# A change to a kernel

A Trainium2 kernel in raw Bass. Each change is traced through the code before it is run; then its result is given, and at the end why.

## The inputs

The reference program's inputs, by name, type and shape:

~~~text
L0_attn_x: float32 [4, 1024, 128]
L0_attn_time_decay: float32 [1, 1, 128]
L0_attn_time_first: float32 [1, 1, 128]
L0_attn_time_mix_k: float32 [1, 1, 128]
L0_attn_time_mix_v: float32 [1, 1, 128]
L0_attn_time_mix_r: float32 [1, 1, 128]
L0_attn_Wk: float32 [128, 128]
L0_attn_Wv: float32 [128, 128]
L0_attn_Wr: float32 [128, 128]
L0_attn_Wo: float32 [128, 128]
L0_ffn_w_gate: int32 [384, 128]
L0_ffn_w_up: int32 [384, 128]
L0_ffn_w_down: int32 [128, 384]
L1_attn_Wq: float32 [128, 128]
L1_attn_bq: float32 [128]
L1_attn_Wk: float32 [128, 128]
L1_attn_bk: float32 [128]
L1_attn_Wv: float32 [128, 128]
L1_attn_bv: float32 [128]
L1_attn_Wo: float32 [128, 128]
L1_attn_bo: float32 [128]
L1_ffn_ln_gamma: float32 [128]
L1_ffn_ln_beta: float32 [128]
L1_ffn_abel_w: float32 [128, 128]
L1_ffn_abel_b: float32 [128]
L1_ffn_moe_gate_w: float32 [128, 8]
L1_ffn_moe_gate_b: float32 [8]
L1_ffn_ew1: float32 [8, 128, 256]
L1_ffn_eb1: float32 [8, 256]
L1_ffn_ew2: float32 [8, 256, 128]
L1_ffn_eb2: float32 [8, 128]
L1_ffn_gens: float32 [3, 128, 128]
L1_ffn_gc_w: float32 [256, 1]
L1_ffn_gc_b: float32 [1]
~~~

## The kernel

This version passes the check below. Parts that the changes do not touch are left out, as marked.

~~~python
from contextlib import ExitStack
import concourse.bass as bass
from concourse import mybir
ALU = mybir.AluOpType
ACT = mybir.ActivationFunctionType
F32 = mybir.dt.float32
F16 = mybir.dt.float16
BF16 = mybir.dt.bfloat16
I32 = mybir.dt.int32
U32 = mybir.dt.uint32
AX = mybir.AxisListType
RMAX = bass.bass_isa.ReduceOp.max
P = 128
TILES = 4
CH = P * TILES
LN_EPS = 1e-5
FLOW_EPS = 1e-6
QSCALE = 1.0 / 127.0
WS = 64.0
TAYLOR = 10
SQUARINGS = 16
HEADS = 16
HD = P // HEADS
SKEW = 6
MM1_BANK = (0, 1, 2, 3, 4, 0, 1, 2, 3, 4, 0, 1, 2, 3, 4, 2)
FAR = -1e38
def bank_free(u):
    before = [v for v in range(u) if MM1_BANK[v] == MM1_BANK[u]]
    if before:
        return before[-1] + 1
    return 1 + max(v for v, b in enumerate(MM1_BANK) if b == MM1_BANK[u]) - len(MM1_BANK)
def after(eng, sem, count):
    if isinstance(count, int) and count <= 0:
        return
    eng.wait_ge(sem, count)
# ... lines 36 to 40 left out
    def __init__(self, eng, sem, per_chunk=0):
        self.eng, self.sem, self.per_chunk = eng, sem, per_chunk
        self.base = self.n = 0
    def at(self, chunk):
        self.base, self.n = self.per_chunk * chunk, 0
    def link(self, instruction, wait=None):
        instruction.then_inc(self.sem, 1)
        self.n += 1
        if wait:
            wait(self.eng, self.sem, self.base + self.n)
        else:
            self.eng.wait_ge(self.sem, self.base + self.n)
    def close(self):
        assert self.n == self.per_chunk, (self.n, self.per_chunk)
def pipeline(eng, first, chunks, step, led=False):
    if not led:
        step(first - 1, 1, True, False, False)
    step(first, 0, True, True, False)
    with eng.Fori(0, (chunks - 2) // 2) as m:
        step(2 * m + (first + 1), 1, True, True, True)
        step(2 * m + (first + 2), 0, True, True, True)
    step(first + chunks - 1, 1, False, True, True)
    step(first + chunks, 0, False, False, True)
def onward_pipeline(eng, first, chunks, step):
    step(first - 1, 1, True, False, False, True)
    step(first, 0, True, True, False, True)
    with eng.Fori(0, (chunks - 4) // 2) as m:
        step(2 * m + (first + 1), 1, True, True, True, True)
        step(2 * m + (first + 2), 0, True, True, True, True)
    step(first + chunks - 3, 1, True, True, True, True)
    step(first + chunks - 2, 0, True, True, True, False)
    step(first + chunks - 1, 1, False, True, True, False)
    step(first + chunks, 0, False, False, True, False)
def deep_pipeline(eng, first, chunks, step):
    step(first - 2, 0, True, False, False, False)
    step(first - 1, 1, True, True, False, False)
    step(first, 0, True, True, True, False)
    with eng.Fori(0, (chunks - 4) // 2) as m:
        step(2 * m + (first + 1), 1, True, True, True, True)
        step(2 * m + (first + 2), 0, True, True, True, True)
    step(first + chunks - 3, 1, True, True, True, True)
    step(first + chunks - 2, 0, False, True, True, True)
    step(first + chunks - 1, 1, False, False, True, True)
    step(first + chunks, 0, False, False, False, True)
class Arena:
    def __init__(self, whole):
        self.whole, self.used = whole, 0
# ... lines 88 to 102 left out
def macaron_kernel(nc, ins, out):
    B, T, C = ins["L0_attn_x"].shape
    TOK = B * T
    NCH = TOK // CH
    NT = TOK // P
    HB = ins["L0_ffn_w_gate"].shape[0] // P
    E, _, EH = ins["L1_ffn_ew1"].shape
    EB = EH // P
    NU = E * EB
    NROT = ins["L1_ffn_gens"].shape[0]
    assert C == P and T == 2 * CH and NCH % 2 == 0 and NU == 16 and HB == 3 and TAYLOR > NCH and SQUARINGS % 2 == 0
    ctx = ExitStack()
    with ctx:
        ctx.enter_context(nc.allow_non_contiguous_dma(reason="small vectors and permuted rows of weights"))
        def sb(name, shape, dt=F32):
            return ctx.enter_context(nc.sbuf_tensor(name, shape, dt))
        def sem(name):
            return ctx.enter_context(nc.semaphore(name))
        psum = ctx.enter_context(nc.psum_tensor("bank", [P, 8 * CH], F32))
        bank = [psum[:, i * CH:(i + 1) * CH] for i in range(8)]
        X = sb("X", [P, NT * P])
# ... lines 124 to 148 left out
        ebw = sb("ebw", [P, P])
# ... lines 150 to 181 left out
        Z = sb("Z", [P, 2, CH])
# ... lines 183 to 190 left out
        f0.hlo = a.take([2 * HB, CH], F16)
# ... lines 192 to 214 left out
        TM_WORDS = a.used
# ... lines 216 to 236 left out
        mo = Buffers()
        mo.xn = a.take([CH])
        mo.xhi = a.take([2, CH], F16)
        mo.xlo = a.take([2, CH], F16)
        mo.wB = a.take([2, E, CH])
        mo.hw = a.take([4, CH])
        mo.hhi = a.take([8, CH], F16)
        mo.hlo = a.take([8, CH], F16)
        mo.ab = a.take([2, CH])
        mo.dm = a.take([CH])
        mo.r = a.take([CH])
        mo.lgs = a.take([TILES, E])
        mo.top = a.take([TILES, E])
        mo.topi = a.take([TILES, E], U32)
        mo.topf = a.take([TILES, E])
        mo.dtop = a.take([TILES])
        mo.th = a.take([TILES])
        mo.eq = a.take([2, TILES, E])
        mo.sum = a.take([TILES, E])
        mo.diff = a.take([TILES, E])
        mo.wde = a.take([E, TILES])
        mo.wd = mo.wde.rearrange("p e t -> p t e")
# ... lines 259 to 286 left out
        mo.wT = a.take([2, CH])
        mo.wrow = a.take([2, P], parts=E * TILES)
# ... lines 289 to 330 left out
        LN = Semaphores()
# ... lines 332 to 337 left out
        FF = Semaphores()
# ... lines 339 to 346 left out
        FF.hhi = sem("ffn_hhi")
        FF.hlo = sem("ffn_hlo")
        FF.down_mm = sem("ffn_down_mm")
        FF.y = sem("ffn_y")
        FF.down = sem("ffn_down")
        TM = Semaphores()
# ... lines 353 to 373 left out
        MO = Semaphores()
        MO.z = sem("moe_z")
        MO.tr = sem("moe_tr")
        MO.x = sem("moe_x")
        MO.own = sem("moe_own")
        MO.xhi = sem("moe_xhi")
        MO.xlo = sem("moe_xlo")
        MO.xn = sem("moe_xn")
        MO.logits = sem("moe_logits")
        MO.dtop = sem("moe_dtop")
        MO.th = sem("moe_th")
        MO.wpair = sem("moe_wpair")
        MO.wpT = sem("moe_wpT")
        MO.wT = sem("moe_wT")
        MO.abel_mm = sem("moe_abel_mm")
        MO.abel = sem("moe_abel")
        MO.mm1 = sem("moe_mm1")
        MO.gelu = sem("moe_gelu")
        MO.wd = sem("moe_wd")
        MO.wback = sem("moe_wback")
        MO.wB = [sem(f"moe_wB{k}") for k in range(E // 2)]
        MO.hw = sem("moe_hw")
        MO.hhi = sem("moe_hhi")
        MO.hlo = sem("moe_hlo")
        MO.mm2 = sem("moe_mm2")
        MO.dm = sem("moe_dm")
        MO.gate = sem("moe_gate")
        MO.tg = sem("moe_tg")
        MO.zadd = sem("moe_zadd")
        MO.m = sem("moe_m")
        MO.r = sem("moe_r")
        MO.rT = sem("moe_rT")
        FL = Semaphores()
# ... lines 407 to 446 left out
        N_CONST = 9
        N_MOE = 11
        N_FLOW = 4 + 4 * 3
        STRIDED = (5, 6)
        LATE = {1: 1, 2: 2, 3: 2, 4: 2, 5: 1, 6: 2}
        FOLD = Buffers()
        FOLD.m, FOLD.turn, FOLD.small, FOLD.out, FOLD.row = 0, (1, 2, 3, 4), 6, (1, 2), 7
        CREDIT = 1
        def wait_apart(eng, sem, count, word=0):
            eng.wait_ge(sem, count)
            eng.memset(spare[:, word:word + 1], 0.0)
        def tile_of(c, t, number):
            return t * NCH + c if number in STRIDED else c * TILES + t
        def chunk_cols(view, chunks, number):
            if number in STRIDED:
                return view.rearrange("p (b n) -> p b n", b=TILES)[:, :, chunks]
            return view[:, chunks.start * TILES:chunks.stop * TILES]
# ... lines 464 to 501 left out
        stored = ctx.enter_context(nc.semaphore("stored"))
# ... lines 503 to 505 left out
        wrows = nc.dram_tensor("wrows", [2, E, CH], F32).ap()
# ... lines 507 to 510 left out
        def _(sp):
            sp.dma_start(sm.G, ins["L1_ffn_gens"].rearrange("r p c -> p r c")).then_inc(S0.w_gens, 16)
            for k, name in enumerate(("gate", "up")):
                sp.dma_start(sm.wi[:, k, :].rearrange("p (j d) -> p j d", d=P),
                             ins[f"L0_ffn_w_{name}"].rearrange("(j p) d -> p j d", p=P)).then_inc(S0.w_ffn0, 16)
            sp.dma_start(sm.wi[:, 2, :], ins["L0_ffn_w_down"]).then_inc(S0.w_ffn0, 16)
            sp.dma_start(X3[:, 0:TILES, :], x_tiles[:, 0:TILES, :]).then_inc(S0.x_first, 16)
            for k, name in enumerate(("Wk", "Wv", "Wr", "Wo")):
                sp.dma_start(sm.wa[:, k, :], ins[f"L0_attn_{name}"]).then_inc(S0.w_attn0, 16)
            for k, name in enumerate(("time_decay", "time_first", "time_mix_k", "time_mix_v", "time_mix_r")):
                sp.dma_start(tvec[:, k:k + 1], ins[f"L0_attn_{name}"].rearrange("a b c -> c (a b)"))\
                  .then_inc(S0.w_attn0, 16)
            for c in range(1, NCH):
                sp.dma_start(X3[:, c * TILES:(c + 1) * TILES, :], x_tiles[:, c * TILES:(c + 1) * TILES, :])\
                  .then_inc(S0.x_rest, 16)
            ew2_rows = ins["L1_ffn_ew2"].rearrange("e (j p) d -> p (e j) d", p=P)
            for half in (slice(0, NU // 2), slice(NU // 2, NU)):
                sp.dma_start(sm.ew2[:, half, :], ew2_rows[:, half, :]).then_inc(S0.w_ew2, 16)
            moe_loads = [
                (sm.ew1.rearrange("p (e j) n -> p e (j n)", j=EB), ins["L1_ffn_ew1"].rearrange("e c h -> c e h")),
                (sm.ab, ins["L1_ffn_abel_w"]),
                (sm.eb2, ins["L1_ffn_eb2"]),
                (gamma[:, :], ins["L1_ffn_ln_gamma"].rearrange("(c o) -> c o", o=1)),
                (beta[:, :], ins["L1_ffn_ln_beta"].rearrange("(c o) -> c o", o=1)),
                (abel_b[:, :], ins["L1_ffn_abel_b"].rearrange("(c o) -> c o", o=1)),
                (eb1[:, :], ins["L1_ffn_eb1"].rearrange("e (j p) -> p (e j)", p=P)),
                (gate_w[:, :], ins["L1_ffn_moe_gate_w"]),
                (gate_b[:, :], ins["L1_ffn_moe_gate_b"].rearrange("(o e) -> o e", o=1)),
                (gcw[:, :], ins["L1_ffn_gc_w"].rearrange("(a p) o -> p (a o)", p=P)),
                (gcb[:, :], ins["L1_ffn_gc_b"].rearrange("(o e) -> o e", o=1)),
            ]
            assert len(moe_loads) == N_MOE
            for dst, src in moe_loads:
                sp.dma_start(dst, src).then_inc(S0.w_moe, 16)
            for k, name in enumerate(("Wq", "Wk", "Wv", "Wo")):
                sp.dma_start(fw[:, k, :], ins[f"L1_attn_{name}"]).then_inc(S0.w_flow, 16)
            for k, name in enumerate(("bq", "bk", "bv", "bo")):
                for r in range(3):
                    sp.dma_start(sm.bias[r:r + 1, k * P:(k + 1) * P],
                                 ins[f"L1_attn_{name}"].rearrange("(o c) -> o c", o=1)).then_inc(S0.w_flow, 16)
            def routes(c):
                sp.wait_ge(MO.wT, c + 1)
                for k in range(E // 2):
                    after(sp, MO.wB[k], 16 * c)
                sp.dma_start(wrows[c % 2].rearrange("e (t k) -> (e t) k", k=P), mo.wrow[:, c % 2, :])\
                    .then_inc(MO.wd, 16)
                sp.wait_ge(MO.wd, 16 * (c + 1))
                after(sp, MO.hw, NU * (c - 1))
                for k in range(E // 2):
                    sp.dma_start(mo.wB[:, c % 2, 2 * k:2 * k + 2, :],
                                 wrows[c % 2, 2 * k:2 * k + 2, :].partition_broadcast(P)).then_inc(MO.wB[k], 16)
                sp.dma_start(mo.wT[0:E, c % 2, :], wrows[c % 2]).then_inc(MO.wback, 16)
            def store(c):
                sp.wait_ge(MO.x, c + (NCH + 1 + CREDIT))
                sp.dma_start(out_parts[:, :, c:c + 1, :], X4[:, :, c:c + 1, :]).then_inc(stored, 16)
            for c in range(NCH):
                routes(c)
            routes(NCH)
            for c in range(NCH):
                if c + 1 < NCH:
                    routes(NCH + c + 1)
                if c:
                    store(c - 1)
            store(NCH - 1)
            sp.wait_ge(stored, 16 * NCH)
        @block.gpsimd
        def _(pool):
            def setup():
                pool.memset(ident[:, :], 0.0).then_inc(S0.pool, 1)
                pool.memset(sm.ident3, 0.0).then_inc(S0.pool, 1)
                pool.wait_ge(S0.pool, 1)
                pool.affine_select(out=ident[:, :], in_=ident[:, :], compare_op=ALU.not_equal, fill=1.0, base=0,
                                   pattern=[[-1, P]], channel_multiplier=1).then_inc(S0.eye, 1)
                pool.wait_ge(S0.pool, 2)
                pool.affine_select(out=sm.ident3, in_=sm.ident3, compare_op=ALU.not_equal, fill=1.0, base=0,
                                   pattern=[[0, NROT], [-1, P]], channel_multiplier=1).then_inc(S0.eye, 1)
                pool.memset(neghalf[:, :], -0.5)
                pool.memset(eps[:, :], LN_EPS)
                pool.memset(blockones[:, :], 1.0).then_inc(S0.pool, 1)
                pool.memset(ebw[:, :], 0.0).then_inc(S0.consts, 1)
                pool.memset(ones[:, :], 1.0).then_inc(S0.consts, 1)
                pool.memset(ones3[:, :], 1.0).then_inc(S0.consts, 1)
                pool.memset(bias_rows[:, :, :], 0.0).then_inc(S0.consts, 1)
                pool.memset(until[:, :], 1.0).then_inc(S0.pool, 1)
                pool.memset(last_row[:, :], 1.0).then_inc(S0.pool, 1)
                pool.iota(place[:, :], [[P, NCH]], base=1, channel_multiplier=1,
                          allow_small_or_imprecise_dtypes=True).then_inc(S0.consts, 1)
                pool.iota(iota8[:, :, :], [[0, TILES], [1, E]], base=0, channel_multiplier=0,
# ... lines 599 to 638 left out
                def link(instruction):
                    norm_chain.link(instruction)
# ... lines 641 to 652 left out
            def keep_part(number, chunks):
                def link(instruction):
                    norm_chain.link(instruction)
                part = lambda whole: chunk_cols(whole[:, :], chunks, number if number in STRIDED else 0)
                link(pool.tensor_tensor(part(veps), part(var), part(eps), ALU.add))
                link(pool.tensor_tensor(part(rstd), part(veps), part(neghalf), ALU.pow))
                link(pool.tensor_tensor(part(nbias), part(nmean), part(rstd), ALU.mult))
                link(pool.tensor_scalar(part(keep), part(rstd), 0.5, 1.0, ALU.mult, ALU.add))
                link(pool.tensor_scalar(part(shift), part(nbias), 0.5, None, ALU.mult))
                pool.memset(pool_spare[:, :], 0.0).then_inc(LN.keep, 1)
            def low_fold(blocks):
                for g in blocks:
                    pool.wait_ge(S0.fhi, g + 1)
                    pool.tensor_tensor(ew2lo[:, TILES * g:TILES * g + TILES, :].rearrange("p a b -> p (a b)"),
                                       sm.blkT[:, g, :],
                                       ew2hi[:, TILES * g:TILES * g + TILES, :].rearrange("p a b -> p (a b)"),
                                       ALU.subtract).then_inc(S0.flo, 1)
            def ahead(S, first, number):
# ... lines 671 to 683 left out
                if number == 3:
                    pool.wait_ge(S0.small2, 1)
                    pool.memset(mo.wT, 0.0)
                    low_fold((2, 3))
            def ffn0(S, first, number):
                def step(i, p, lead, mid, lag):
                    if mid:
                        for j in range(HB if lead else HB - 1):
                            u = HB * p + j
                            pool.wait_ge(S.hhi, HB * i + j + 1)
                            pool.tensor_tensor(f0.hlo[:, u, :], f0.h[:, u % 2, :], f0.hhi[:, u, :],
                                               ALU.subtract).then_inc(S.hlo, 1)
                        if number == 3 and not lag:
                            low_fold((0, 1))
                pipeline(pool, first, NCH, step, led=number == 1)
# ... lines 699 to 719 left out
            def experts(S, first, number):
                def step(i, p, lead, mid, lag):
                    def low(u):
                        pool.wait_ge(S.hhi, NU * i + u + 1)
                        pool.tensor_tensor(mo.hlo[:, u % 8, :], mo.hw[:, u % 4, :], mo.hhi[:, u % 8, :],
                                           ALU.subtract).then_inc(S.hlo, 1)
                    for u in range(NU):
                        if mid:
                            low(u)
                pipeline(pool, first, NCH, step)
# ... lines 730 to 732 left out
                def key_value(c, b):
                    pool.wait_ge(S.kc, c + 1)
                    pool.wait_ge(S.v, c + 1)
                    after(pool, S.s, 2 * (TILES * (c - 1) + b) + 2)
                    key = fl.kc[:, c % 2, b * P:(b + 1) * P].rearrange("p (h o d) -> p h o d", d=HD, o=1)
                    value = fl.v[:, c % 3, b * P:(b + 1) * P].rearrange("p (h m o) -> p h m o", o=1, m=HD)
                    pool.tensor_tensor(fl.kv[:, b, :].rearrange("p (h m d) -> p h m d", d=HD, m=HD),
                                       key.to_broadcast([P, HEADS, HD, HD]), value.to_broadcast([P, HEADS, HD, HD]),
                                       ALU.mult).then_inc(S.kv, 1)
                def scaled(out, x, factor):
                    heads = factor.shape[1]
                    return pool.tensor_tensor(out.rearrange(by_head, d=HD), x.rearrange(by_head, d=HD),
                                              factor.rearrange("p (g o) -> p g o", o=1).to_broadcast([P, heads, HD]),
                                              ALU.mult)
# ... lines 747 to 768 left out
        def _(act):
            A = act.activation
# ... lines 771 to 794 left out
            def fold_a():
                act.wait_ge(S0.small, 1)
                A(sm.eb2T, bank[FOLD.m][:, 0:E], ACT.Copy).then_inc(S0.eb2T, 1)
                for g in range(NU // TILES):
                    act.wait_ge(S0.ft, g + 1)
                    A(sm.blkT[:, g, :], bank[FOLD.turn[g]][:, :], ACT.Copy).then_inc(S0.fT, 1)
                    if g == 0:
                        act.wait_ge(S0.mtp, 1)
                        A(sm.MT, bank[FOLD.m][:, 0:P], ACT.Copy).then_inc(S0.mt, 1)
                    if g == 1:
                        act.wait_ge(S0.mtp, 2)
                        A(sm.R, bank[FOLD.m][:, 0:P], ACT.Copy).then_inc(S0.mt, 1)
            def fold_b():
                for g in range(NU // TILES):
                    act.wait_ge(S0.fm, g + 1)
                    A(ew2hi[:, TILES * g:TILES * g + TILES, :].rearrange("p a b -> p (a b)"),
                      bank[FOLD.out[g % 2]][:, :], ACT.Copy, scale=WS)
                    A(sm.blkT[:, g, :], bank[FOLD.out[g % 2]][:, :], ACT.Copy, scale=WS).then_inc(S0.fhi, 1)
                act.wait_ge(S0.fm, NU // TILES + 1)
                act.wait_ge(S0.consts, N_CONST)
                A(ebw[0:E, :], bank[FOLD.small][0:E, P:2 * P], ACT.Copy, scale=WS).then_inc(S0.fhi, 1)
            def normalise(c, zp, sem, first, number, tiles=range(TILES)):
                scale, bias = (rr, nbias2) if number in (4, 6) else (rstd, nbias)
                parts = (1, 2, 3, 4) if number == 5 else (1, 2, 4)
                if tiles[0] == 0 and isinstance(c, int) and c < first + len(parts):
                    act.wait_ge(LN.rstd, 4 * (number - 1) + parts[c - first])
                for t in tiles:
                    tile = tile_of(c - first, t, number)
                    last = A(Z[:, zp, t * P:(t + 1) * P], X[:, bass.ds(tile * P, P)], ACT.Identity,
                             bias=bias[:, bass.ds(tile, 1)], scale=scale[:, bass.ds(tile, 1)])
                if tiles[-1] == TILES - 1:
                    last.then_inc(sem, 1)
            def ahead(S, first, number):
                if number > 1:
                    normalise(first, 0, S.z, first, number)
            def ffn0(S, first, number):
                def step(i, p, lead, mid, lag):
                    def low(j):
                        act.wait_ge(S.h, HB * i + j + 1)
                        A(f0.hhi[:, HB * p + j, :], f0.h[:, (HB * p + j) % 2, :], ACT.Copy).then_inc(S.hhi, 1)
# ... lines 835 to 862 left out
                    def decays(m):
                        act.wait_ge(S.d, 2 * (i + 1) + m + 1)
                        for k, sign in enumerate((-1.0, 1.0) if m == 0 else (1.0, -1.0)):
                            A(tm.rl[:, 2 * m + k, :], tm.d[:, m, :], ACT.Relu, scale=sign).then_inc(S.rl, 1)
                        act.wait_ge(S.rl, 4 * (i + 1) + 2 * m + 2)
                        if m:
                            after(act, S.n12, 2 * i)
                        A(tm.ex[:, 4 * n + 2 * m:4 * n + 2 * m + 2, :], tm.rl[:, 2 * m:2 * m + 2, :], ACT.Exp,
                          scale=-1.0).then_inc(S.ex, 1)
# ... lines 872 to 900 left out
                    def high(c, u):
                        act.wait_ge(S.hw, NU * c + u + 1)
                        after(act, S.mm2, NU * c + u - 7)
                        A(mo.hhi[:, u % 8, :], mo.hw[:, u % 4, :], ACT.Copy).then_inc(S.hhi, 1)
                    def copies(i):
                        act.wait_ge(S.tr, i + 2)
                        A(mo.xn, bank[6][:, :], ACT.Copy).then_inc(S.xn, 1)
                        A(mo.xhi[:, 1 - p, :], bank[6][:, :], ACT.Copy).then_inc(S.xhi, 1)
# ... lines 909 to 937 left out
                def turned_output(c):
                    act.wait_ge(S.oTp, c + 1)
                    after(act, S.out, c)
                    A(fl.oT, bank[4], ACT.Copy).then_inc(S.oT, 1)
                def gates(a):
                    act.wait_ge(S.qkp, a + 1)
                    after(act, S.qq, a - 1)
                    qk = fl.qk[:, a % 2, :].rearrange("p (s b c) -> p b s c", s=2, c=P)
                    for m in range(2):
                        A(qk[:, 2 * m:2 * m + 2, :, :], bank[1 + m].rearrange("p (b s c) -> p b s c", b=2, c=P),
                          ACT.Sigmoid).then_inc(S.sig, 1)
                def value_copy(a):
                    act.wait_ge(S.vp, a + 1)
                    after(act, S.kv, TILES * (a - 2))
                    after(act, S.bd, a - 2)
                    A(fl.v[:, a % 3, :], bank[0], ACT.Copy).then_inc(S.v, 1)
# ... lines 954 to 995 left out
        def _(dve):
            TS, TT, STT = dve.tensor_scalar, dve.tensor_tensor, dve.scalar_tensor_tensor
# ... lines 998 to 1010 left out
                def low(k):
                    dve.wait_ge(S0.f0hi, k + 1)
                    TT(f0lo[:, k, :], bank[k][:, 0:HB * P], f0hi[:, k, :], ALU.subtract).then_inc(S0.f0lo, 1)
# ... lines 1014 to 1064 left out
            def fold_a():
                small = bank[FOLD.row]
                dve.wait_ge(S0.small2, 1)
                dve.tensor_copy(gate_b4[:, :, :], small[:, 0:E].rearrange("p (o e) -> p o e", o=1)
                                .to_broadcast([P, TILES, E]))
                TS(gcbh[:, :], small[:, E:E + 1], 0.5, None, ALU.mult)
                TT(eb1[:, :], eb1[:, :], small[:, 2 * E:2 * E + NU], ALU.add)
                TT(abel_b[:, :], abel_b[:, :], small[:, 2 * E + NU:2 * E + NU + 1], ALU.add).then_inc(S0.flo, 1)
            def tile_stats(c, number=0):
                for t in range(TILES):
                    tile = tile_of(c, t, number)
                    last = dve.bn_stats(stats[:, bass.ds(tile, 1), :], X[:, bass.ds(tile * P, P)])
                last.then_inc(LN.bn, 1)
            norm_chain = Chain(dve, LN.dve)
            def variances(number, last):
                split = NCH - LATE[number]
                chunks = slice(split, NCH) if last else slice(1 if number == 1 else 0, split)
                dve.wait_ge(LN.bn, NCH * number - 1 - (0 if last else LATE[number]))
                variance_of(chunks, number if number == 6 else 0, LN.var, number in (4, 6))
# ... lines 1084 to 1100 left out
            def ahead(S, first, number):
                if number > 1:
                    variances(number, True)
            def add_to_x(c, first, in0, scalar, sem, number=0):
                xc = X[:, bass.ds((c - first) * CH, CH)]
                if number in STRIDED:
                    xc = X4[:, :, bass.ds(c - first, 1), :]
                    in0 = in0.rearrange("p (b n c) -> p b n c", b=TILES, n=1)
                STT(out=xc, in0=in0, scalar=scalar, in1=xc, op0=ALU.mult, op1=ALU.add).then_inc(sem, 1)
            def finish_x(c, first, in0, scalar, sem, count):
                add_to_x(c, first, in0, scalar, sem)
                wait_apart(dve, sem, count)
                tile_stats(c - first)
            def mixing_init():
                dve.memset(tm.XN[:, 0:1], 0.0)
                dve.memset(tm.PM[:, 0:1], FAR)
                dve.memset(tm.SA[:, 0:1], 0.0)
                dve.memset(tm.SB[:, 0:1], 0.0).then_inc(TM.init, 1)
            def ffn0(S, first, number):
                if first == 0:
                    dve.memset(spare[:, 1:2], 0.0).then_inc(S.x, CREDIT)
                def step(i, p, lead, mid, lag):
                    if mid:
                        for j in range(HB):
# ... lines 1125 to 1129 left out
                            dve.wait_ge(S.sg, HB * i + j + 1)
                            after(dve, S.hlo, HB * i + j - 1)
                            STT(out=f0.h[:, u, :], in0=bank[3 + u][:, :], scalar=QSCALE, in1=f0.sg[:, u, :],
                                op0=ALU.mult, op1=ALU.mult).then_inc(S.h, 1)
                            if not lead and j == 1:
                                variances(number + 1, False)
                    if lead and not mid:
                        dve.wait_ge(S.xhi, i + 2)
                        TT(f0.xlo[:, 1 - p, :], bank[0][:, :], f0.xhi[:, 1 - p, :], ALU.subtract)\
                            .then_inc(S.xlo, 1)
                    if lag:
                        dve.wait_ge(S.down, i)
                        add_to_x(i - 1, first, bank[7][:, :], 0.5 * QSCALE, S.x)
                        if mid and not lead:
                            u = HB * p + HB - 1
                            dve.wait_ge(S.hhi, HB * i + HB)
                            dve.wait_ge(S.hlo, HB * i + HB - 1)
                            TT(f0.hlo[:, u, :], f0.h[:, u % 2, :], f0.hhi[:, u, :], ALU.subtract).then_inc(S.hlo, 1)
                        if not mid and number == 1:
                            mixing_init()
# ... lines 1150 to 1152 left out
            def mixing(S, first, number):
# ... lines 1154 to 1156 left out
                def step(i, p, far, lead, mid, lag):
# ... lines 1158 to 1195 left out
                    if lag and mid and not lead:
                        variances(number + 1, False)
                    if lag:
                        dve.wait_ge(S.out, i)
                        finish_x(i - 1, first, bank[7][:, :], -1.0, S.x, i + CREDIT)
                deep_pipeline(dve, first, NCH, step)
            def experts(S, first, number):
# ... lines 1203 to 1205 left out
                ZADD = (8, 11, 12, 14)
                def step(i, p, lead, mid, lag):
                    if lag and not mid and number < 6:
                        variances(number + 1, False)
                    n = 1 - p
                    for u in range(NU):
                        if lag and u == 3:
                            dve.wait_ge(S.mm2, NU * i)
                            dve.wait_ge(S.abel, i)
                            STT(out=mo.dm, in0=bank[5][:, :], scalar=0.5 / WS, in1=mo.ab[:, n, :],
                                op0=ALU.mult, op1=ALU.subtract).then_inc(S.dm, 1)
                        if mid:
                            dve.wait_ge(S.gelu, NU * i + u + 1)
                            if u % (2 * EB) == 0:
                                dve.wait_ge(S.wB[u // (2 * EB)], 16 * i + 16)
                            after(dve, S.hlo, NU * i + u - 3)
                            TT(mo.hw[:, u % 4, :], bank[MM1_BANK[u]][:, :], mo.wB[:, p, u // EB, :], ALU.mult)\
                                .then_inc(S.hw, 1)
# ... lines 1224 to 1236 left out
                        if lead and u == 10:
                            dve.wait_ge(S.wpT, i + 2)
                            after(dve, S.wd, 16 * i)
                            dve.tensor_copy(mo.wrow[:, n, :], bank[7][0:E * TILES, 0:P]).then_inc(S.wT, 1)
                        if lag and u == 10:
                            dve.wait_ge(S.tg, i)
# ... lines 1243 to 1276 left out
                            if first == 0:
                                finish_x(i - 1, first, bank[6][:, :], 0.5, S.x, i + CREDIT)
                            else:
                                add_to_x(i - 1, first, bank[6][:, :], 0.5, S.x, number)
                pipeline(dve, first, NCH, step)
            def flow(S, first, number):
                G = TILES * HEADS
                def turn(c, b):
                    for h in range(2):
                        n = 2 * (TILES * c + b) + h
                        dve.wait_ge(S.s, n + 1)
                        dve.wait_ge(S.qq, c + 1)
                        query = fl.qq[:, c % 2, b * P + h * P // 2:b * P + (h + 1) * P // 2]
                        query = query.rearrange("p (h o d) -> p h o d", d=HD, o=1)
                        TT(fl.prod[:, b % 2, h * CH:(h + 1) * CH].rearrange("p (h m d) -> p h m d", d=HD, m=HD),
                           bank[5 + h].rearrange("p (h m d) -> p h m d", d=HD, m=HD),
                           query.to_broadcast([P, HEADS // 2, HD, HD]), ALU.mult).then_inc(S.prod, 1)
                    dve.wait_ge(S.prod, 2 * (TILES * c + b) + 2)
                    after(dve, S.oTp, c - 1)
                    dve.tensor_reduce(fl.o1[:, c % 2, b * P:(b + 1) * P],
                                      fl.prod[:, b % 2, :].rearrange("p (x d) -> p x d", d=HD), AX.X, ALU.add)\
                        .then_inc(S.o1, 1)
                def row_dots(count, x, cum, out, sem_pr, sem):
                    STT(out=fl.pr, in0=x, scalar=FLOW_EPS, in1=cum, op0=ALU.add, op1=ALU.mult).then_inc(sem_pr, 1)
                    dve.wait_ge(sem_pr, count)
                    dve.tensor_reduce(out, fl.pr.rearrange("p (g d) -> p g d", d=HD), AX.X, ALU.add)\
                        .then_inc(sem, 1)
                def leave(c):
                    dve.wait_ge(S.out, c + 1)
                    add_to_x(c, first, bank[1 if c == NCH - 1 else 0], 1.0, S.x, number)
                    wait_apart(dve, S.x, c + 1)
                    tile_stats(c, number)
                dve.wait_ge(S0.place, 1)
                for i in range(-1, NCH + 1):
                    a, b, c = i + 1, i, i - 1
                    now = 0 <= b < NCH
                    if b == NCH:
                        variances(number + 1, False)
                    if 0 <= c:
                        turn(c, 0)
                        turn(c, 1)
                    if 1 <= c < NCH - 1:
                        leave(c - 1)
                    if now:
                        dve.wait_ge(S.c2, b + 1)
                        row_dots(b + 1, fl.qk[:, b % 2, :], psum[:, 3 * CH:5 * CH], fl.con, S.pr2, S.con)
                    if 0 <= c and b != NCH - 1:
                        turn(c, 2)
                    if now:
                        dve.wait_ge(S.ccp, b + 1)
                        dve.reciprocal(fl.rc, bank[3][:, 0:G]).then_inc(S.rc, 1)
                        dve.wait_ge(S.rc, b + 1)
                        after(dve, S.kc, b)
                        STT(out=fl.comp, in0=fl.cs, scalar=place[:, b:b + 1], in1=fl.rc, op0=ALU.mult, op1=ALU.mult)\
                            .then_inc(S.comp, 1)
                        dve.wait_ge(S.sa, b + 1)
                        dve.wait_ge(S.r1, b + 1)
                        after(dve, S.qq, b)
                        TT(fl.f, fl.r1[:, 0:G], fl.sa, ALU.mult).then_inc(S.f, 1)
                    if b == NCH - 1:
                        turn(c, 2)
                    if now and b:
                        dve.wait_ge(S.bd, b)
                        after(dve, S.oTp, b - 1)
                        TT(fl.bdm[:, b % 2, :].rearrange("p (b x) -> p b x", b=TILES),
                           bank[7].rearrange("p (b x) -> p b x", b=TILES),
                           blockones[:, :].rearrange("p (o x) -> p o x", o=1).to_broadcast([P, TILES, P]), ALU.mult)\
                            .then_inc(S.bdm, 1)
                    if a < NCH:
                        dve.wait_ge(S.c1, a + 1)
                        row_dots(a + 1, fl.qk[:, a % 2, :], psum[:, CH:3 * CH], fl.den, S.pr, S.den1)
                    if 0 <= c:
                        turn(c, 3)
                    if a < NCH:
                        dve.wait_ge(S.den1, a + 1)
                        after(dve, S.f, a)
                        dve.reciprocal(fl.r1, fl.den).then_inc(S.r1, 1)
                        dve.wait_ge(S.r1, a + 1)
                        after(dve, S.w2, a)
                        TS(fl.rn, fl.r1, place[:, a:a + 1], None, ALU.mult).then_inc(S.rn, 1)
                leave(NCH - 2)
                leave(NCH - 1)
            setup()
            stages(dve, ffn0, mixing, experts, flow, ahead)
        @block.tensor
        def _(pe):
            mm, tr = pe.matmul, pe.transpose
            def three(dst, whi, wlo, xhi, xlo, start=True, stop=True):
                mm(dst, whi, xhi, start=start, stop=False, skip_group_check=True)
                mm(dst, whi, xlo, start=False, stop=False, skip_group_check=True)
                return mm(dst, wlo, xhi, start=False, stop=stop, skip_group_check=True)
            def setup():
                pe.wait_ge(S0.eye, 1)
# ... lines 1370 to 1374 left out
                for n in range(TAYLOR - 1):
                    for r in range(NROT):
                        pe.wait_ge(S0.rot, NROT * n + r + 1)
                        mm(bank[5 + r][:, 0:P], sm.GT[:, r, :], rot(r), start=True, stop=True).then_inc(S0.hp, 1)
                    if n < 3:
                        pe.wait_ge(S0.cast, 1)
# ... lines 1381 to 1391 left out
                for i in range(SQUARINGS):
                    for r in range(NROT):
                        pe.wait_ge(S0.pair if i else S0.gt, NROT * (i - 1) + r + 1 if i else r + 2)
                        mm(bank[5 + r][:, 0:P], rotT(r), rot(r), start=True, stop=True)
                        mm(bank[5 + r][:, P:2 * P], rot(r), rotT(r), start=True, stop=True).then_inc(S0.loop_pe, 1)
                    if i == 0:
                        pe.wait_ge(S0.f0lo, 1)
# ... lines 1399 to 1402 left out
            def fold_a():
# ... lines 1404 to 1406 left out
                for g in range(NU // TILES):
# ... lines 1408 to 1410 left out
                    if g == 0:
                        pe.wait_ge(S0.rots, NROT)
                        pe.wait_ge(S0.eb2T, 1)
                        mm(bank[FOLD.m][:, 0:P], rot(1), rotT(0), start=True, stop=True).then_inc(S0.mtp, 1)
                    if g == 1:
                        pe.wait_ge(S0.mt, 1)
                        mm(bank[FOLD.m][:, 0:P], sm.MT, rot(2), start=True, stop=True).then_inc(S0.mtp, 1)
            def fold_small():
                small = bank[FOLD.row]
                pe.wait_ge(S0.w_moe, 16 * N_MOE)
                pe.wait_ge(S0.folds, 2)
                mm(small[:, 0:E], ones[:, :], gate_b[:, :], start=True, stop=False, skip_group_check=True)
                mm(small[:, 0:E], beta_all[:, :], gate_w[:, :], start=False, stop=True, skip_group_check=True)
                mm(small[:, E:E + 1], ones[:, :], gcb[:, :], start=True, stop=True)
                for u in range(NU):
                    mm(small[:, 2 * E + u:2 * E + u + 1], sm.ew1[:, u, :], beta[:, 0:1], start=True, stop=True)
                mm(small[:, 2 * E + NU:2 * E + NU + 1], sm.ab, beta[:, 0:1], start=True, stop=True)\
                    .then_inc(S0.small2, 1)
            def fold_b():
                pe.wait_ge(S0.mt, 2)
                for g in range(NU // TILES):
                    pe.wait_ge(S0.fT, g + 1)
                    if g == 2:
                        keep_busy(10, FOLD.turn[2])
                    after(pe, S0.fhi, g - 1)
                    for n in range(TILES):
                        last = mm(bank[FOLD.out[g % 2]][:, n * P:(n + 1) * P], sm.blkT[:, g, n * P:(n + 1) * P],
                                  sm.R, start=True, stop=True)
                    last.then_inc(S0.fm, 1)
                mm(bank[FOLD.small][0:E, P:2 * P], sm.eb2T, sm.R, start=True, stop=True).then_inc(S0.fm, 1)
            def keep_busy(n, to):
                w = f0hi[:, :, :].rearrange("p a b -> p (a b)")
                for _ in range(n):
                    mm(bank[to][:, :], w[:, 0:P], w[:, P:P + CH], start=True, stop=True, skip_group_check=True)
            def turn_chunk(z, zp, sem_z, value, sem_out, to=0):
                pe.wait_ge(sem_z, value)
                for t in range(TILES):
                    last = tr(bank[to][:, t * P:(t + 1) * P], z[:, zp, t * P:(t + 1) * P], ident[:, :])
                last.then_inc(sem_out, 1)
            def ffn0(S, first, number):
                def step(i, p, lead, mid, lag):
                    for j in range(HB):
# ... lines 1453 to 1462 left out
                        if lag and j == 1:
                            for m in range(HB):
                                pe.wait_ge(S.hlo, HB * i + m + 1 - HB)
                                u = HB * (1 - p) + m
                                w = slice(m * P, (m + 1) * P)
                                last = three(bank[5][:, :], f0hi[:, 2, w], f0lo[:, 2, w], f0.hhi[:, u, :],
                                             f0.hlo[:, u, :], start=(m == 0), stop=(m == HB - 1))
                            last.then_inc(S.down_mm, 1)
                        if number == 1 and mid and not lag and j == 1:
# ... lines 1472 to 1484 left out
            def mixing(S, first, number):
                def step(i, p, far, lead, mid, lag):
# ... lines 1487 to 1495 left out
                        fold_small()
                    if lag:
                        pe.wait_ge(S.y, i)
                        after(pe, S.x, i - 1 + CREDIT)
                        for t in range(TILES):
                            tok = slice(t * P, (t + 1) * P)
                            last = mm(bank[7][:, tok], tm.y[:, 1 - p, tok], woT[:, :], start=True, stop=True)
                        last.then_inc(S.out, 1)
                    if mid and not lead:
                        fold_b()
                    if far:
                        o = p * CH
                        if not lead:
                            pe.wait_ge(S.init, 1)
                        pe.wait_ge(S.xn, i + 3)
                        for m in (0, 2, 1):
                            if mid and m == 0:
                                pe.wait_ge(S.d, 2 * (i + 1))
                            if mid and m == 2:
                                pe.wait_ge(S.sr, i + 1)
                            if mid and m == 1:
                                pe.wait_ge(S.e2v, i + 1)
                            to = bank[1 + 3 * p + m][:, :]
                            mm(to, wnow[:, m, :], tm.XN[:, o + 1:o + 1 + CH], start=True, stop=False)
                            mm(to, wlast[:, m, :], tm.XN[:, o:o + CH], start=False, stop=True).then_inc(S.kv, 1)
                    if lead and not far:
                        keep_busy(24, 0)
                deep_pipeline(pe, first, NCH, step)
            def experts(S, first, number):
                TAIL = {0: (10,), 1: (11, 12), 2: (13, 14), 3: (15,)}
                def step(i, p, lead, mid, lag):
                    n = 1 - p
                    def second(c, cp, u):
                        pe.wait_ge(S.hlo, NU * c + u + 1)
                        if u == 0:
                            after(pe, S.dm, c)
                            pe.wait_ge(S.wback, 16 * c + 16)
                            mm(bank[5][:, :], ebw[:, :], mo.wT[:, cp, :], start=True, stop=False,
                               skip_group_check=True)
                        three(bank[5][:, :], ew2hi[:, u, :], ew2lo[:, u, :], mo.hhi[:, u % 8, :],
                              mo.hlo[:, u % 8, :], start=False, stop=(u == NU - 1)).then_inc(S.mm2, 1)
                    for u in range(NU):
                        if mid:
                            if u == 0:
                                pe.wait_ge(S.xlo, i + 1)
                            if u == 5 and not lag:
                                keep_busy(8, 5)
                            after(pe, S.hw, NU * i + bank_free(u))
                            three(bank[MM1_BANK[u]][:, :], ew1hi[:, u, :], ew1lo[:, u, :], mo.xhi[:, p, :],
                                  mo.xlo[:, p, :]).then_inc(S.mm1, 1)
                        for v in TAIL.get(u, ()) if lag else ():
                            second(i - 1, n, v)
                        if mid and u >= SKEW:
                            second(i, p, u - SKEW)
                        if lead and u == 1:
                            after(pe, S.x, i)
                            turn_chunk(Z, n, S.z, i + 2, S.tr, 6)
                        if lag and u == 8:
                            pe.wait_ge(S.abel, i)
                            if lead:
                                pe.wait_ge(S.xlo, i + 2)
                            mm(bank[6][:, :], gate_ab[:, :], mo.ab[:, n, :], start=True, stop=False,
                               skip_group_check=True)
                            pe.wait_ge(S.dm, i)
                            mm(bank[6][:, :], gate_dm[:, :], mo.dm, start=False, stop=True,
                               skip_group_check=True).then_inc(S.gate, 1)
                        if lead and u == 3:
                            pe.wait_ge(S.xn, i + 2)
                            if mid:
                                pe.wait_ge(S.wT, i + 1)
                            elif number == 4:
                                pe.wait_ge(FF.x, 2 * NCH + CREDIT)
                            after(pe, S.abel, i)
                            for t in range(TILES):
                                last = mm(bank[7][:, t * E:(t + 1) * E], mo.xn[:, t * P:(t + 1) * P], gate_g[:, :],
                                          start=True, stop=True)
                            last.then_inc(S.logits, 1)
# ... lines 1573 to 1586 left out
                        if mid and u == 12:
                            if lead:
                                pe.wait_ge(S.wT, i + 2)
                            three(bank[7][:, :], abhi[:, :], ablo[:, :], mo.xhi[:, p, :], mo.xlo[:, p, :])\
                                .then_inc(S.abel_mm, 1)
                pipeline(pe, first, NCH, step)
            def flow(S, first, number):
                pe.wait_ge(S0.bias_rows, CH // (2 * P) + 2 * TILES)
                G = TILES * HEADS
                def tile(t):
                    return slice(t * P, (t + 1) * P)
                def add(dst, w, x, start, stop):
                    return mm(dst, w, x, start=start, stop=stop, skip_group_check=True)
                def states(c, b):
                    pe.wait_ge(S.kv, TILES * c + b + 1)
                    for h in range(2):
                        after(pe, S.prod, 2 * (TILES * c + b) + h - 1)
                        mm(bank[5 + h], until[:, :], fl.kv[:, b, h * CH:(h + 1) * CH], start=True, stop=True)\
                            .then_inc(S.s, 1)
                def carried(to, m, carry):
                    add(bank[to + m], last_row[:, :], carry[:, m * CH:(m + 1) * CH], True, False)
                def running(to, m, x):
                    return add(bank[to + m], until[:, :], x[:, (1 - m) * CH:(2 - m) * CH], False, True)
                def second_carry(b):
                    after(pe, S.snap2, b)
                    after(pe, S.qqT, b)
                    after(pe, S.oT, b - 1)
                    if b == 0:
                        pe.wait_ge(S.init, 2)
                    for m in range(2):
                        carried(3, m, fl.cum2)
                def second_sum(b):
                    pe.wait_ge(S.w2, b + 1)
                    for m in range(2):
                        last = running(3, m, fl.w2)
                    last.then_inc(S.c2, 1)
                def first_sum(a):
                    if a == 0:
                        pe.wait_ge(S.init, 2)
                    pe.wait_ge(S.sig, 2 * a + 1)
                    carried(1, 0, fl.cum1)
                    pe.wait_ge(S.sig, 2 * a + 2)
                    carried(1, 1, fl.cum1)
                    for m in range(2):
                        last = running(1, m, fl.qk[:, a % 2, :])
                    last.then_inc(S.c1, 1)
                def queries_keys(a):
                    pe.wait_ge(S.xT, a + 1)
                    for m in range(2):
                        add(bank[1 + m], ones3[:, :], bias_rows[:, 0, :], True, False)
                        for n in range(2):
                            last = add(bank[1 + m][:, 2 * P * n:2 * P * (n + 1)], fl.xT[:, tile(2 * m + n)],
                                       fw[:, 0:2, :].rearrange("p a b -> p (a b)"), False, n == 1)
                    last.then_inc(S.qkp, 1)
                def values(a):
                    after(pe, S.x, a - 2)
                    add(bank[0], ones3[:, :], bias_rows[:, 1, :], True, False)
                    for t in range(TILES):
                        last = add(bank[0][:, tile(t)], fl.xT[:, tile(t)], fw[:, 2, :], False, t == TILES - 1)
                    last.then_inc(S.vp, 1)
                def turned_output(c):
                    pe.wait_ge(S.o1, TILES * c + TILES)
                    pe.wait_ge(S.qqT, c + 1)
                    after(pe, S.bdm, c)
                    pe.wait_ge(S.pr2, min(c + 2, NCH))
                    pe.wait_ge(S.snap2, min(c + 2, NCH))
                    for t in range(TILES):
                        if c:
                            add(bank[4][:, tile(t)], fl.bdm[:, c % 2, tile(t)], fl.qqT[:, c % 2, tile(t)],
                                True, False)
                        last = add(bank[4][:, tile(t)], fl.o1[:, c % 2, tile(t)], ident[:, :], c == 0, True)
                    last.then_inc(S.oTp, 1)
                def project(c):
                    pe.wait_ge(S.oT, c + 1)
                    pe.wait_ge(S.v, min(c + 3, NCH))
                    to = bank[1 if c == NCH - 1 else 0]
                    add(to, ones3[:, :], bias_rows[:, 2, :], True, False)
                    for t in range(TILES):
                        last = add(to[:, tile(t)], fl.oT[:, tile(t)], fw[:, 3, :], False, t == TILES - 1)
                    last.then_inc(S.out, 1)
                for i in range(-1, NCH + 1):
# ... lines 1668 to 1699 left out
                    if now:
                        pe.wait_ge(S.cs, b + 1)
                        pe.wait_ge(S.snap2, b + 1)
                        last = mm(bank[3][:, 0:G], until[:, :], fl.cs, start=True, stop=(b == 0))
                        if b:
                            pe.wait_ge(S.snap3, b)
                            last = mm(bank[3][:, 0:G], last_row[:, :], fl.cum3, start=False, stop=True)
                        last.then_inc(S.ccp, 1)
                    if i == 0:
# ... lines 1709 to 1738 left out
_INS = ["L0_attn_x", "L0_attn_time_decay", "L0_attn_time_first", "L0_attn_time_mix_k", "L0_attn_time_mix_v",
# ... lines 1740 to 1744 left out
def kernel(**inputs):
# ... lines 1746 to 1751 left out
    for name in _INS:
        a = _np.ascontiguousarray(inputs[name])
        arrays[f"in_{name}_dram"] = a
        args[name] = nc.dram_tensor(f"in_{name}_dram", a.shape, _mybir.dt.from_np(a.dtype), kind="ExternalInput").ap()
    shape = tuple(inputs["L0_attn_x"].shape)
    out = nc.dram_tensor("out_0_dram", shape, _mybir.dt.float32, kind="ExternalOutput").ap()
# ... lines 1758 to 1761 left out
~~~

## The check

Each version is built for the chip and then run in the instruction-level simulator with its race detector on. The run must end, and the outputs must be finite and agree with the reference within bounds. A version can fail by a data race, a semaphore race, a deadlock, NaN or inf, wrong values, a read of memory that it has not written, or a refusal by the build. The simulator fills memory that was never written with NaN and refuses most reads of bytes that still belong to an earlier tile.

## Change 1, to the kernel above

~~~diff
--- before.py
+++ after.py
@@ -1310,8 +1310,6 @@
                 for i in range(-1, NCH + 1):
                     a, b, c = i + 1, i, i - 1
                     now = 0 <= b < NCH
-                    if b == NCH:
-                        variances(number + 1, False)
                     if 0 <= c:
                         turn(c, 0)
                         turn(c, 1)
@@ -1320,6 +1318,8 @@
                     if now:
                         dve.wait_ge(S.c2, b + 1)
                         row_dots(b + 1, fl.qk[:, b % 2, :], psum[:, 3 * CH:5 * CH], fl.con, S.pr2, S.con)
+                    if b == NCH - 1:
+                        variances(number + 1, False)
                     if 0 <= c and b != NCH - 1:
                         turn(c, 2)
                     if now:
@@ -1529,11 +1529,12 @@
                         pe.wait_ge(S.hlo, NU * c + u + 1)
                         if u == 0:
                             after(pe, S.dm, c)
+                        if u == NU // 2:
                             pe.wait_ge(S.wback, 16 * c + 16)
-                            mm(bank[5][:, :], ebw[:, :], mo.wT[:, cp, :], start=True, stop=False,
+                            mm(bank[5][:, :], ebw[:, :], mo.wT[:, cp, :], start=False, stop=False,
                                skip_group_check=True)
                         three(bank[5][:, :], ew2hi[:, u, :], ew2lo[:, u, :], mo.hhi[:, u % 8, :],
-                              mo.hlo[:, u % 8, :], start=False, stop=(u == NU - 1)).then_inc(S.mm2, 1)
+                              mo.hlo[:, u % 8, :], start=(u == 0), stop=(u == NU - 1)).then_inc(S.mm2, 1)
                     for u in range(NU):
                         if mid:
                             if u == 0:
~~~

### Trace

1. Hunks, in order.
   - DVE `flow`: `variances(number + 1, False)` leaves the head of trip i = NCH and goes after `row_dots(b + 1, ...)` in trip i = NCH-1. It touches LN.bn, LN.var, stats and the statistics columns.
   - PE `experts.second`: the seed matmul `ebw` x `mo.wT[:, cp, :]` into bank 5, with `pe.wait_ge(S.wback, 16 * c + 16)`, goes from u = 0 to u = 8 and becomes start=False.
   - The first `three` now has `start=(u == 0)`.

2. Variances: are enough statistics issued by then? `number == 4` sits in experts, so flow is number 5 and the call is for 6. It waits LN.bn >= 6·NCH - 1 - LATE[6] = 6·NCH - 3. Flow starts from 5·NCH - 1, so NCH-2 leaves are needed. `if 1 <= c < NCH - 1: leave(c - 1)` gives leave(NCH-3) at c = NCH-2, which is trip i = NCH-1 and above the new position. Leaves 0..NCH-3 are exactly NCH-2, so the wait is met by earlier DVE work.

3. Could the call overwrite statistics that stage 5 still reads? The preceding row_dots waits `S.c2 >= NCH`. That needs the last chunk's queries and keys, hence its xT and its ACT normalise. All normalise reads of rstd and nbias therefore precede it. The body of variance_of is left out and nothing is assumed of it.

4. Bank 5 arithmetic. At u = 0 the first `mm` of `three` has start=True. The Trainium skill's PSUM page says such a matmul clears the written bits of the whole 2 KiB bank over the quadrants it writes, and the output is all 512 columns and 128 partitions. Products u = 0..7 then set every bit, and the seed at u = 8 adds. Only u = 15 stops. `after(pe, S.dm, c)` stays at u = 0, so the previous chunk's read is finished first. `keep_busy(8, 5)` is at slot u = 5, before second(.., 0) at slot 6. The sum is the same apart from rounding order.

5. Is mo.wT overwritten before the later read? The write for c+2 follows `after(sp, MO.hw, NU * (c + 1))`. The seed is in second(c, 8), issued at slot 14, before mm1 of u = 15. Matmuls complete in program order by the skill's tensor engine page, and the last hw follows gelu 15 and that mm1. The read precedes the overwrite.

6. Does the moved wait still see only its own chunk's increments? `MO.wback` is one semaphore for all chunks: `sp.dma_start(mo.wT[0:E, c % 2, :], wrows[c % 2]).then_inc(MO.wback, 16)`. Routes(c+1) starts on `sp.wait_ge(MO.wT, c + 2)`, then waits wB[k] >= 16(c+1), wd >= 16(c+2) and hw >= 16c. None of these is the wback DMA of chunk c.

7. Run c = 0. DVE raises wT to 2 in step 0 at `if lead and u == 10`. PE itself waits for that at slot 12: `if lead: pe.wait_ge(S.wT, i + 2)`. The wback wait for 16 now comes at slot 14, after it. Once wT is 2, SP may run routes(1) and issue its wback DMA while PE has not passed `wait_ge(S.wback, 16)`.

8. Could the chunk 0 DMA be known complete by another road? SP holds back on the four wB semaphores with `after(sp, MO.wB[k], 16 * c)`, but never waits wback. DVE's hw needs wB, gelu and hlo, not wback. The skill's DMA page says that queue order does not order completion, and that with two DMAs in flight on one semaphore a later DMA's engine increments can fill an earlier count. So to the detector 16 can be reached by a mix of routes(0) and routes(1).

9. Why could the old place be closed? There the wback wait stood at slot 6. The transposes feeding wT are in left-out lines, but slot 12 waits on their result; if issued after slot 6, routes(1) depended on PE passing the wait. At slot 14 that ordering is impossible, whatever the unseen lines say. A middle chunk repeats it with 16c+16 whenever lead is set.

10. Ranking: variances, bank 5 accumulation and mo.wT reuse close. The wback wait is unordered with the next chunk's increments on every schedule, as a matter of dependencies. The forecast is a semaphore race on moe_wback in the first experts stage.

Verdict before the run: it fails with a semaphore race (chance of passing: 6 in 100).

### Result

The version failed with a semaphore race.

~~~text
SemaphoreRace: SP (I-121) increments semaphore 198:moe_wback from 16 to 32 and is not ordered after PE (I-8404)'s wait for it >= 16, which can be met by SP (I-109) (incremented it to 16) and also by this update: on hardware the wait may pass after either.
~~~

## Trying a fix

Steps 7 to 9 found this: PE I-8404 is chunk 0's wait for moe_wback >= 16, SP I-109 is the increment from `routes(0)`, and SP I-121 that from `routes(1)`. Only the moved wait is at fault; it returns to u = 0, while the seed matmul stays at `NU // 2`.

~~~diff
--- before.py
+++ after.py
@@ -1530,6 +1530,6 @@
                         if u == 0:
                             after(pe, S.dm, c)
+                            pe.wait_ge(S.wback, 16 * c + 16)
                         if u == NU // 2:
-                            pe.wait_ge(S.wback, 16 * c + 16)
                             mm(bank[5][:, :], ebw[:, :], mo.wT[:, cp, :], start=False, stop=False,
                                skip_group_check=True)
~~~

The wait stands at slot 6 again, as in the passing kernel, so the next chunk's increment keeps its old order behind it. The seed at slot 14 still follows the wait in PE order, and the write for c + 2 needs a count of `hw` that follows mm1 of u = 15. Bank 5 starts at u = 0 and accumulates through the seed. The remaining risk is the moved `variances` call, whose body and readers are partly left out and which the first message may have hidden. Chance of passing: 88 in 100.

The patched version passed the check.

The run confirms that the moved wait alone brought the race, since the late seed and the early `variances` stayed and passed; the patched version was not run on a chip. The patch cures the fault. It gives up the later wait: PE needs wback from slot 6 again. Two wback semaphores chosen by `c % 2` could keep the wait late; that is untried. That the old order holds at slot 6, and that `hw` of u = 15 follows mm1 of u = 15, rests partly on left-out lines.

## Why change 1 failed

A later increment is safe against a wait for at least a count when it is ordered after the wait, or after the increments that the wait counted. Before the change the first held: DVE raises wT at `u == 10` only after waiting for gelu of u = 10, which likely (the ACT line is left out) follows an mm1 that PE issues behind its wback wait. After the change neither held for the detector: PE reaches the wait at slot 14 only after slot 12 has waited for that wT, and SP never waits for wback.

The trace in hindsight. The forecast of change 1 was right. Steps 6 to 8 decided it. Step 9 rests on left-out transposes for the old placement, and says so; the patched version passes with the wait back at that place, which agrees with it. The patched version keeps the moved variances call and the late seed with start=False, so both were harmless in the simulator, as steps 2 to 5 expected. The body of variance_of stays unseen.

To carry over. When a wait on a semaphore shared by successive DMAs is moved later, check that the issuer of the next DMA still depends on something the waiting engine does after that wait, or on the increments that the wait counts.
